# A change to a kernel

A Trainium2 kernel in raw Bass. Each change is traced through the code before it is run; then its result is given, and at the end why.

## The inputs

From the reference program:

~~~python
kernel_name = 'mk_lm_tower_d1_tok_ids1024_r4_0212c5'
~~~

The reference program's inputs, by name, type and shape:

~~~text
x: int32 [64, 128]
L0_tok_level_emb: float32 [32, 256]
L0_attn_Wq: float32 [256, 256]
L0_attn_Wkv: float32 [512, 256]
L0_attn_Wproj: float32 [256, 256]
L0_attn_bproj: float32 [256]
L0_ffn_gate_w: float32 [8, 256]
L0_ffn_gate_b: float32 [8]
L0_ffn_expert_w: float32 [8, 256, 256]
L0_ffn_expert_b: float32 [8, 256]
~~~

## The kernel

This version passes the check below. Parts that the changes do not touch are left out, as marked.

~~~python
from contextlib import ExitStack
import concourse.bass as bass
from concourse import mybir
F32, BF16 = mybir.dt.float32, mybir.dt.bfloat16
I8, I16, I32 = mybir.dt.int8, mybir.dt.int16, mybir.dt.int32
ALU = mybir.AluOpType
ACT = mybir.ActivationFunctionType
AX = mybir.AxisListType
B, N, C = 64, 128, 256
L, H, D = 32, 16, 16
E, K = 8, 2
SCALE_EMB, EPS = 0.15, 1e-5
OPEN, CLOSE = (40, 91, 123), (41, 93, 125)
QF = 16.0
KC = C // 128
H4 = H // 4
YT = E // 2
GB = 8
NG = B // GB
GS = 32
NT = NG * GS // 128
# ... lines 22 to 25 left out
ROUNDS = GB // 2
FAR = 4096.0
def layer_kernel(nc, x, emb, wqT, wkT, wvT, wpT, bproj, gwT, gb, ew, eb, out, lev_dram):
    ctx = ExitStack()
    with ctx:
        def sb(name, shape, dt=F32):
            return ctx.enter_context(nc.sbuf_tensor(name, shape, dt))
        def sem(name):
            return ctx.enter_context(nc.semaphore(name))
        part_i = sb("part_i", [128, 1], I32)
        part_bits = sb("part_bits", [128, 5], I32)
# ... lines 37 to 46 stand in the diff
        ident = sb("ident", [128, 128], BF16)
# ... lines 48 to 60 stand in the diff
        w_f = {n: sb(f"w{n}_f", [128, KC, C]) for n in "kqvp"}
        w_8 = {n: sb(f"w{n}_8", [128, KC, C], I8) for n in "kqvp"}
        w_b = {n: sb(f"w{n}_b", [128, KC, C], BF16) for n in "kqvp"}
# ... lines 64 to 68 left out
        delta = sb("delta", [B, N])
        scan_in = sb("scan_in", [B, N, 2])
        scan_out = sb("scan_out", [B, N, 2])
        lev = sb("lev", [B, N], BF16)
        sid = sb("sid", [B, N], BF16)
# ... lines 74 to 79 stand in the diff
        deep = sb("deep", [1, 1], I32)
        levT = sb("levT", [128, B], BF16)
        onehot = sb("onehot", [128, 4, L, 16], BF16)
# ... lines 83 to 89 stand in the diff
        cnt2 = sb("cnt2", [128, NT, L], BF16)
        levB = sb("levB", [128, NT, GB * N], BF16)
        pick = sb("pick", [128, NT, GB, N])
# ... lines 93 to 95 left out
        xq = sb("xq", [L, C], BF16)
        xqT4 = sb("xqT4", [128, KC, 4, L], BF16)
        q8 = sb("q8", [128, KC, L], I8)
        k8 = sb("k8", [128, KC, L], I8)
# ... lines 100 to 108 stand in the diff
        ext = sb("ext", [128, NT, H, L])
        den = sb("den", [128, NT, H])
        rden = sb("rden", [128, NT, H])
        p16 = sb("p16", [128, NT, H, L], I16)
        pc = sb("pc", [128, NT, H, L], BF16)
        pcT = sb("pcT", [128, NT, H4, 128], BF16)
        z8 = sb("z8", [128, NT, KC, 128], I8)
        zq = sb("zq", [128, NT, KC, 128], BF16)
        st2 = sb("st2", [128, NT, 6])
# ... lines 118 to 124 stand in the diff
        lgm = sb("lgm", [128, NT, E])
        gt = sb("gt", [128, NT, E, E], BF16)
# ... lines 127 to 141 left out
        ps = ctx.enter_context(nc.psum_tensor("ps", [128, 8, 512], F32))
        bank = [ps[:, i, :] for i in range(8)]
# ... lines 144 to 146 left out
        ps_v = bank[5][:, 256:512]
        ps_levT = bank[3][:, 0:B // 2].bitcast(BF16)
        ps_cnt = bank[4][:, 0:16]
        ps_off = bank[5][0:B, 0:128]
        ps_end = bank[5][0:B, 128:129]
        ps_deep = bank[7][0:1, 128:129]
        ps_cntB = bank[6][0:B, 0:L]
        ps_s = bank[7][:, 0:128].rearrange("p (h l) -> p h l", h=4)
        ps_l = bank[5][:, 0:S]
        ps_cnt2 = bank[6][:, 0:NT * L].rearrange("p (t l) -> p t l", t=NT)
        ps_ex = ps[:, 0:4, 0:S]
        ps_pT = [bank[4 + half][:, 0:128].bitcast(BF16).rearrange("p (i s) -> p i s", i=2) for half in range(2)]
        ps_z = [bank[6 + t][:, 0:KC * 128].rearrange("p (k s) -> p k s", k=KC) for t in range(NT)]
        ps_h = [bank[t][:, 0:C] for t in range(NT)]
        ps_xT = [[bank[b][:, 0:128] for b in banks] for banks in ((2, 3), (3, 5))]
# ... lines 162 to 164 left out
        Y_BANK = (6, 2, 7, 6, 7, 1, 6, 7)
# ... lines 166 to 168 left out
        gw_in, gb_in, eb_in = sem("gw_in"), sem("gb_in"), sem("eb_in")
        ew_in = [sem(f"ew_in{n}") for n in range(YT)]
        lev_out, stored = sem("lev_out"), sem("stored")
        levB_in = [sem(f"levB_in{t}") for t in range(NT)]
# ... lines 173 to 179 stand in the diff
        hb_ready, selF_ready = sem("hb_ready"), sem("selF_ready")
        ve1_ready, xq_ready, xqT_ready = sem("ve1_ready"), sem("xq_ready"), sem("xqT_ready")
        lev_ready, used_ready, flag_ready, sid_ready = (
# ... lines 183 to 196 stand in the diff
        kept_ready, gsum_ready, grec_ready = sem("kept_ready"), sem("gsum_ready"), sem("grec_ready")
        w8_ready = {n: sem(f"w{n}8_ready") for n in "kqvp"}
        wb_ready = {n: sem(f"w{n}b_ready") for n in "kqvp"}
        kb_ready, s8_ready, s16_ready, pcT_ready = sem("kb_ready"), sem("s8_ready"), sem("s16_ready"), sem("pcT_ready")
# ... lines 201 to 206 stand in the diff
        xqT_ps, k_ps, q_ps, v_ps = sem("xqT_ps"), sem("k_ps"), sem("q_ps"), sem("v_ps")
        levT_ps, off_ps, deep_ps, cnt_ps, cntB_ps = (
            sem("levT_ps"), sem("off_ps"), sem("deep_ps"), sem("cnt_ps"), sem("cntB_ps"))
        s_ps, l_ps, cnt2_ps, ex_ps, pT_ps, z_ps = (
            sem("s_ps"), sem("l_ps"), sem("cnt2_ps"), sem("ex_ps"), sem("pT_ps"), sem("z_ps"))
        h_ps, xT_ps, lg_ps, gT_ps, bias_ps, y_ps, o_ps = (
# ... lines 213 to 220 left out
        WARM = 2, 2
# ... lines 222 to 271 left out
        def _(pool):
            p = nc.gpsimd
# ... lines 274 to 285 stand in the diff
                                channel_multiplier=-1).then_inc(below_half, 1)
            for i, m in enumerate((below, upto)):
# ... lines 288 to 308 stand in the diff
                    p.tensor_tensor(rs2[:, t:t + 1], ve2[:, t:t + 1], mhalf[:, :], ALU.pow).then_inc(rs2_ready, 1)
            one_block(0)
            pool.wait_ge(deep_ready, 1)
            more = pool.value_load(deep[0:1, 0:1], min_val=0, max_val=B)
# ... lines 313 to 318 left out
        def _(act):
# ... lines 320 to 325 left out
            def to_bf16(n):
                act.wait_ge(w8_ready[n], 1)
                a.activation(w_b[n][:, :, :], w_8[n][:, :, :], ACT.Copy, scale=1 / QF).then_inc(wb_ready[n], 1)
# ... lines 329 to 335 left out
            a.activation(kb[:, :, :], k8[:, :, :], ACT.Copy, scale=1 / QF).then_inc(kb_ready, 1)
            act.wait_ge(q_ps, 1)
            a.activation(q8[:, :, :], ps_q, ACT.Copy, scale=QF).then_inc(q8_ready, 1)
            act.wait_ge(q8_ready, 1)
            a.activation(qb[:, :, :], q8[:, :, :], ACT.Copy, scale=1 / QF).then_inc(qb_ready, 1)
            to_int8("v")
            act.wait_ge(s_ps, 1)
            a.activation(s8[:, :, :], ps_s, ACT.Copy, scale=D ** -0.5 * QF).then_inc(s8_ready, 1)
            act.wait_ge(s8_ready, 1)
            a.activation(sb16[:, :, :], s8[:, :, :], ACT.Copy).then_inc(s16_ready, 1)
            def one_block(blk):
                first = isinstance(blk, int)
                act.wait_ge(ex_ps, blk + 1)
                for t in range(NT):
                    a.activation(ex[:, t].rearrange("p (i h) l -> p i (h l)", i=H4),
                                 ps_ex[:, :, 128 * t:128 * t + 128], ACT.Exp, scale=1 / QF).then_inc(ex_ready, 1)
                if first:
                    to_bf16("v")
# ... lines 354 to 360 stand in the diff
                        a.activation(pcT[:, t, 2 * half:2 * half + 2], ps_pT[half], ACT.Copy).then_inc(pcT_ready, 1)
                def values(t):
# ... lines 363 to 365 left out
                    a.activation(zq[:, t], z8[:, t], ACT.Copy, scale=1 / QF).then_inc(zq_ready, 1)
                def transposed(t):
                    for k in range(KC):
# ... lines 369 to 375 stand in the diff
                    a.activation(gateT[:, t], ps_gT[t], ACT.Copy).then_inc(gateT_ready, 1)
                def exponentials(t):
                    act.wait_ge(top_ready, NT * blk + t + 1)
                    a.activation(exg[:, t], lgm[:, t], ACT.Exp).then_inc(exg_ready, 1)
                def move(t, r):
                    for i in range(QG):
                        n = QG * (ROUNDS * t + r) + i
                        if by_act(n):
                            act.wait_ge(o_ps, n + 1)
                            b0 = GB * (QG * t + i) + 2 * r
                            a.activation(stage[:, b0:b0 + 2, :].rearrange("p b c -> p (b c)"), x_bank(t, r, i),
                                         ACT.Copy).then_inc(act_staged, 1)
                heads_down(0, range(1))
# ... lines 389 to 408 stand in the diff
            act.wait_ge(deep_ready, 1)
            more = act.value_load(deep[0:1, 0:1], min_val=0, max_val=B)
# ... lines 411 to 416 left out
        def _(dve):
            v = nc.vector
            done = [0]
            def mark(ins):
                done[0] += 1
                ins.then_inc(dve_s, 1)
                return done[0]
            def need(n):
# ... lines 425 to 444 stand in the diff
            need(d1)
            d2 = mark(v.scalar_tensor_tensor(delta[:, :], tok91[:, :], float(OPEN[1]), delta[:, :], ALU.is_equal, ALU.add))
            need(s1)
            s2 = mark(v.bn_aggr(mv1[:, :], st1[:, :]))
            need(d2)
            d3 = mark(v.scalar_tensor_tensor(delta[:, :], tok[:, :], float(CLOSE[0]), delta[:, :], ALU.is_equal, ALU.subtract))
            need(s2)
# ... lines 452 to 467 left out
            v.tensor_scalar(used[:, :], lev_max[:, 0:1].broadcast_to([B, 128]), 1.0, None, ALU.add).then_inc(used_ready, 1)
            dve.wait_ge(xqT_ps, 1)
            v.tensor_copy(xqT4[:, :, :, :], ps_xqT.rearrange("p k (a l) -> p k a l", a=1)
# ... lines 471 to 508 stand in the diff
                    dve.wait_ge(next_rows, 4 * blk)
                    owners(blk)
                if first:
# ... lines 512 to 517 left out
                if first:
                    dve.wait_ge(cnt_ps, 1)
                    v.tensor_tensor(cnt[:, :, :], ps_cnt.rearrange("p (a j) -> p a j", a=1).broadcast_to([128, 4, 16]),
                                    mask_v[:, :].rearrange("p (g a) -> p g a", a=1).broadcast_to([128, 4, 16]),
                                    ALU.mult).then_inc(cnt_ready, 1)
                    dve.wait_ge(bp_in, 16)
# ... lines 524 to 529 stand in the diff
                def probabilities(t):
                    n = NT * blk + t + 1
                    c = cnt2[:, t:t + 1, :].broadcast_to([128, H, L])
                    if t == 0:
# ... lines 534 to 561 stand in the diff
                                    .broadcast_to([128, H4, 4, D]), ALU.mult).then_inc(v_ready, 1)
# ... lines 563 to 569 stand in the diff
                    dve.wait_ge(st2_ready, NT * blk + t + 1)
                    if not first:
                        v.memset(tick[0:1, 0:1], 0.0)
# ... lines 573 to 580 stand in the diff
                        dve.wait_ge(levB_in[t], 16 * QG)
                    v.tensor_scalar(pick[:, t].rearrange("p j n -> p (j n)")[:, at], levB[:, t, at], lev_p[:, :], None,
                                    ALU.is_equal).then_inc(pick_ready, 1)
                def gating(t):
# ... lines 585 to 617 left out
                def combine(t, n):
                    s = YT * t + n
                    dve.wait_ge(y_ps, SLOTS * blk + s + 1)
                    for odd in range(2):
                        e = 2 * n + odd
                        at, y, g = acc[:, t, odd, :], bank[Y_BANK[s]][:, odd * C:(odd + 1) * C], gate_x[:, t, e:e + 1]
                        if e == 0:
                            dve.wait_ge(gate_ready, 2 * (NT * blk + t + 1))
                            ins = v.tensor_scalar(at, y, g, None, ALU.mult)
                        elif e == 1:
                            dve.wait_ge(h1_ready, NT * blk + t + 1)
                            ins = v.scalar_tensor_tensor(at, y, g, h1[:, t], ALU.mult, ALU.add)
                        else:
                            dve.wait_ge(y_read, E * (NT * blk + t) + e - 1)
                            if e == E - 2:
                                dve.wait_ge(biased, NT * blk + t + 1)
                            ins = v.scalar_tensor_tensor(at, y, g, at, ALU.mult, ALU.add)
                        ins.then_inc(y_read, 1)
# ... lines 636 to 643 left out
                def move(t, r):
                    for i in range(QG):
                        n = QG * (ROUNDS * t + r) + i
                        if first and by_act(n):
                            continue
                        dve.wait_ge(o_ps, MOVES * blk + n + 1)
                        b0 = GB * (QG * t + i) + 2 * r
                        at = stage[:, b0:b0 + 2, :].rearrange("p b c -> p (b c)")
                        if first:
                            v.tensor_copy(at, x_bank(t, r, i)).then_inc(dve_staged, 1)
                        else:
# ... lines 655 to 661 stand in the diff
                gating(0)
# ... lines 663 to 688 stand in the diff
            dve.wait_ge(deep_ready, 1)
            more = dve.value_load(deep[0:1, 0:1], min_val=0, max_val=B)
# ... lines 691 to 696 left out
        @block.tensor
        def _(pe):
# ... lines 699 to 705 stand in the diff
            pe.wait_ge(xq_ready, 1)
            for k in range(KC):
                ins = nc.tensor.transpose(ps_xqT[:, k, :], xq[:, k * 128:(k + 1) * 128], ident[0:L, 0:L])
# ... lines 709 to 714 left out
            for w, o, done in (("k", ps_k, k_ps), ("q", ps_q, q_ps)):
                pe.wait_ge(wb_ready[w], 1)
                for m in range(KC):
                    for k in range(KC):
                        ins = mm(o[:, m, :], w_b[w][:, k, m * 128:(m + 1) * 128], xqT4[:, k, 0, :],
                                 start=(k == 0), stop=(k == KC - 1))
                ins.then_inc(done, 1)
            def counts(j0, j1):
                for j in range(j0, j1):
# ... lines 724 to 741 stand in the diff
                if not first:
                    pe.wait_ge(dve_staged, DVE_MOVES + MOVES * (blk - 1))
                rows = bsel[:, :, :].rearrange("p g s -> p (g s)")
# ... lines 745 to 763 left out
                for t in range(NT):
                    ins = mm(ps_cnt2[:, t, :], rows[:, 128 * t:128 * t + 128], cntB[:, :], start=True, stop=True)
                ins.then_inc(cnt2_ps, 1)
                def embedded(t):
                    mm(ps_h[t], selF[:, 128 * t:128 * t + 128], hb[:, :], start=True, stop=False, skip_group_check=True)
                if first:
                    pe.wait_ge(hb_ready, 1)
                pe.wait_ge(selF_ready, blk + 1)
# ... lines 772 to 789 stand in the diff
                                                  pc[:, t, 4 * i:4 * i + 4, :].rearrange("p h l -> p (h l)"), ident[:, :])
                        if i % 2:
                            ins.then_inc(pT_ps, 1)
# ... lines 793 to 822 stand in the diff
                        pe.wait_ge(gw_in, 16)
                    for k in range(KC):
# ... lines 825 to 830 stand in the diff
                    if first and t == 0:
                        pe.wait_ge(eb_in, 16)
                    pe.wait_ge(gateT_ready, NT * blk + t + 1)
                    mm(ps_bias[t], gateT[:, t], ebs[:, :], start=True, stop=True).then_inc(bias_ps, 1)
                def experts(t, n, ks=range(KC)):
                    s = YT * t + n
                    before = [m for m in range(s) if Y_BANK[m] == Y_BANK[s]]
                    if before and 0 in ks:
                        pe.wait_ge(y_read, E * NT * blk + 2 * (before[-1] + 1))
                    if s == 5 and 0 in ks:
                        pe.wait_ge(h1_ready, NT * (blk + 1))
                    if first and t == 0:
                        pe.wait_ge(ew_in[n], 16)
                    for k in ks:
                        if n == 0:
                            pe.wait_ge(xT_ready, KC * (NT * blk + t) + k + 1)
                        ins = mm(bank[Y_BANK[s]], xT[:, t, k, :], ews[:, n, k, :], start=(k == 0), stop=(k == KC - 1))
                    if KC - 1 in ks:
                        ins.then_inc(y_ps, 1)
                def expand(t, r):
# ... lines 851 to 862 left out
                    for half in range(2):
                        for i in range(QG):
                            q = slice(32 * i, 32 * i + 32)
                            ins = mm(x_bank(t, r, i)[:, half * C:(half + 1) * C], pick[q, t, 2 * r + half, :],
                                     res[q, t, :], start=True, stop=True)
# ... lines 868 to 908 stand in the diff
            more = pe.value_load(deep[0:1, 0:1], min_val=0, max_val=B)
            with pe.If(more > 0):
# ... lines 911 to 944 left out
~~~

## The check

Each version is built for the chip and then run in the instruction-level simulator with its race detector on. The run must end, and the outputs must be finite and agree with the reference within bounds. A version can fail by a data race, a semaphore race, a deadlock, NaN or inf, wrong values, a read of memory that it has not written, or a refusal by the build. The simulator fills memory that was never written with NaN and refuses most reads of bytes that still belong to an earlier tile.

## Change 1, to the kernel above

~~~diff
--- before.py
+++ after.py
@@ -37,10 +37,11 @@
         part_f = sb("part_f", [128, 5])
         lev_s = sb("lev_s", [128, 1])
         lev_p = sb("lev_p", [128, 1])
+        turn = sb("turn", [B, 1])
         last = sb("last", [B, 1])
         col = sb("col", [128, 128])
         scol = sb("scol", [128, NG, GS])
-        gcol = [sb(f"gcol_{i}", [B, NG, GS], BF16) for i in range(3)]
+        gcol = sb("gcol", [B, NG, GS])
         ones = sb("ones", [128, 128], BF16)
         below = [sb(f"below_{i}", [B, B], BF16) for i in range(2)]
         upto = [sb(f"upto_{i}", [B, B], BF16) for i in range(2)]
@@ -48,13 +49,12 @@
         identF = sb("identF", [128, 128])
         lower = sb("lower", [128, E, E], BF16)
         mask_v = sb("mask_v", [128, 4], BF16)
-        mask_k = sb("mask_k", [128, 8], BF16)
+        mask_k = sb("mask_k", [128, 2], BF16)
         rep = sb("rep", [128, L], BF16)
         zeros = sb("zeros", [B, 2 * N])
         mhalf = sb("mhalf", [128, 1])
         lev_table = sb("lev_table", [128, 1, L, 16], BF16)
         tick = sb("tick", [1, 1])
-        warm_up = sb("warm_up", [128, 512], BF16)
         tok = sb("tok", [B, N], I32)
         emb_s = sb("emb_s", [L, C])
         bp = sb("bp", [L, C])
@@ -74,6 +74,7 @@
         lev_max = sb("lev_max", [B, 1])
         used = sb("used", [B, 128], BF16)
         off = sb("off", [B, 1])
+        start = sb("start", [B, 1])
         end = sb("end", [B, 1])
         offB = sb("offB", [B, 128], BF16)
         deep_flag = sb("deep_flag", [B, 1], BF16)
@@ -83,7 +84,6 @@
         cnt = sb("cnt", [128, 4, 16], BF16)
         cntB = sb("cntB", [B, L], BF16)
         past = sb("past", [B, NG, GS], BF16)
-        begun = sb("begun", [B, NG, GS], BF16)
         bsel = sb("bsel", [B, NG, GS], BF16)
         lsel = sb("lsel", [128, S], BF16)
         selF = sb("selF", [L, S])
@@ -100,9 +100,15 @@
         v8 = sb("v8", [128, C], I8)
         qb = sb("qb", [128, KC, L], BF16)
         kb = sb("kb", [128, KC, L], BF16)
-        k_blk = sb("k_blk", [128, KC, 8, L], BF16)
+        k_blk = sb("k_blk", [128, KC, 2, L], BF16)
         v_blk = sb("v_blk", [128, H4, 4, D], BF16)
         hb = sb("hb", [L, C])
+        hb_copy = sb("hb_copy", [L, C])
+        hb_mean = sb("hb_mean", [L, 1])
+        hbc = sb("hbc", [L, C])
+        wp_sum = sb("wp_sum", [128, KC])
+        wp_mean = sb("wp_mean", [128, KC])
+        mean_parts = sb("mean_parts", [128, 2, KC], BF16)
         s8 = sb("s8", [128, 4, L], I8)
         sb16 = sb("sb16", [128, 4, L], BF16)
         ex = sb("ex", [128, NT, H, L])
@@ -118,7 +124,6 @@
         mv2 = sb("mv2", [128, NT, 2])
         ve2 = sb("ve2", [128, NT])
         rs2 = sb("rs2", [128, NT])
-        xc = sb("xc", [128, NT, C])
         xT = sb("xT", [128, NT, KC, 128])
         lg = sb("lg", [128, NT, E])
         ntop = sb("ntop", [128, NT])
@@ -173,7 +178,8 @@
         part_ready, col_ready, mhalf_ready = sem("part_ready"), sem("col_ready"), sem("mhalf_ready")
         scan_const, ones_ready = sem("scan_const"), sem("ones_ready")
         below_half, below_ready = sem("below_half"), sem("below_ready")
-        table_ready, scol_ready, gcol_step = sem("table_ready"), sem("scol_ready"), sem("gcol_step")
+        table_ready, scol_ready, gcol_ready = sem("table_ready"), sem("scol_ready"), sem("gcol_ready")
+        onehot2_ready = sem("onehot2_ready")
         rs1_ready, rs2_ready = sem("rs1_ready"), sem("rs2_ready")
         dve_s = sem("dve_s")
         ident_ready, identF_ready = sem("ident_ready"), sem("identF_ready")
@@ -183,14 +189,14 @@
             sem("lev_ready"), sem("used_ready"), sem("flag_ready"), sem("sid_ready"))
         levT_ready, onehot_ready, cnt_ready = sem("levT_ready"), sem("onehot_ready"), sem("cnt_ready")
         deep_ready, k_blk_ready, v_ready = sem("deep_ready"), sem("k_blk_ready"), sem("v_ready")
-        past_ready, begun_ready, bsel_ready, lsel_ready = (
-            sem("past_ready"), sem("begun_ready"), sem("bsel_ready"), sem("lsel_ready"))
+        past_ready, bsel_ready, lsel_ready = sem("past_ready"), sem("bsel_ready"), sem("lsel_ready")
+        tok_done, hi_ready, parts_ready = sem("tok_done"), sem("hi_ready"), sem("parts_ready")
         ext_ready, den_ready, rden_ready, p16_ready, pc_ready = (
             sem("ext_ready"), sem("den_ready"), sem("rden_ready"), sem("p16_ready"), sem("pc_ready"))
-        pick_ready, ve2_ready, xc_ready = sem("pick_ready"), sem("ve2_ready"), sem("xc_ready")
+        pick_ready, ve2_ready = sem("pick_ready"), sem("ve2_ready")
         top_ready, gate_ready, y_read = sem("top_ready"), sem("gate_ready"), sem("y_read")
         res_ready = sem("res_ready")
-        dve_staged, warm_ready, next_rows = sem("dve_staged"), sem("warm_ready"), sem("next_rows")
+        dve_staged, next_rows = sem("dve_staged"), sem("next_rows")
         st2_ready, mv2_ready, lg_ready, ntop_ready, eq_ready, eql_ready, gts_ready, rank_ready = (
             sem("st2_ready"), sem("mv2_ready"), sem("lg_ready"), sem("ntop_ready"), sem("eq_ready"), sem("eql_ready"),
             sem("gts_ready"), sem("rank_ready"))
@@ -201,6 +207,7 @@
         k8_ready, q8_ready, qb_ready, v8_ready = sem("k8_ready"), sem("q8_ready"), sem("qb_ready"), sem("v8_ready")
         offB_ready, half_ready, biased = sem("offB_ready"), sem("half_ready"), sem("biased")
         cntB_ready, cnt2_ready = sem("cntB_ready"), sem("cnt2_ready")
+        hb_mean_ready, hbc_ready = sem("hb_mean_ready"), sem("hbc_ready")
         ex_ready, z8_ready, zq_ready, xT_ready = sem("ex_ready"), sem("z8_ready"), sem("zq_ready"), sem("xT_ready")
         exg_ready, gateT_ready, h1_ready, act_staged = (
             sem("exg_ready"), sem("gateT_ready"), sem("h1_ready"), sem("act_staged"))
@@ -274,12 +281,16 @@
             p.iota(part_i[:, :], pattern=[[0, 1]], base=0, channel_multiplier=1).then_inc(part_ready, 1)
             p.iota(col[:, :], pattern=[[1, 128]], base=0, channel_multiplier=0,
                    allow_small_or_imprecise_dtypes=True).then_inc(col_ready, 1)
-            p.memset(mhalf[:, :], -0.5).then_inc(mhalf_ready, 1)
             p.memset(ones[:, :], 1.0).then_inc(ones_ready, 1)
-            p.memset(warm_up[:, :], 0.0).then_inc(warm_ready, 1)
             p.memset(scan_in[:, :, 1], float(L - 1)).then_inc(scan_const, 1)
             p.memset(zeros[:, :], 0.0).then_inc(scan_const, 1)
+            p.memset(mhalf[:, :], -0.5).then_inc(mhalf_ready, 1)
+            p.iota(lev_table[:, :, :, :], pattern=[[0, 1], [1, L], [0, 16]], base=0, channel_multiplier=0,
+                   allow_small_or_imprecise_dtypes=True).then_inc(table_ready, 1)
+            p.iota(gcol[:, :, :], pattern=[[-GB * int(FAR), NG], [1, GS]], base=0, channel_multiplier=int(FAR),
+                   allow_small_or_imprecise_dtypes=True).then_inc(gcol_ready, 1)
             pool.wait_ge(ones_ready, 1)
+            pool.wait_ge(tok_done, 1)
             o = ones[0:B, 0:B]
             for m, first in ((below, -1), (upto, 0)):
                 p.affine_select(m[0][:, :], o, pattern=[[8, 8], [1, 8]], compare_op=ALU.is_ge, fill=0.0, base=first,
@@ -288,21 +299,16 @@
                 pool.wait_ge(below_half, i + 1)
                 p.affine_select(m[1][:, :], m[0][:, :], pattern=[[-8, 8], [0, 8]], compare_op=ALU.is_ge, fill=0.0, base=0,
                                 channel_multiplier=1).then_inc(below_ready, 1)
-            p.iota(lev_table[:, :, :, :], pattern=[[0, 1], [1, L], [0, 16]], base=0, channel_multiplier=0,
-                   allow_small_or_imprecise_dtypes=True).then_inc(table_ready, 1)
             pool.wait_ge(mhalf_ready, 1)
             pool.wait_ge(ve1_ready, 1)
             p.tensor_tensor(rs1[:, :], ve1[:, :], mhalf[0:L, :], ALU.pow).then_inc(rs1_ready, 1)
-            p.iota(gcol[0][:, :, :], pattern=[[0, NG], [1, GS]], base=0, channel_multiplier=0,
-                   allow_small_or_imprecise_dtypes=True).then_inc(gcol_step, 1)
-            pool.wait_ge(gcol_step, 1)
-            p.affine_select(gcol[1][:, :, :], gcol[0][:, :, :], pattern=[[-8, NG], [0, GS]], compare_op=ALU.is_ge,
-                            fill=-512.0, base=0, channel_multiplier=1).then_inc(gcol_step, 1)
-            pool.wait_ge(gcol_step, 2)
-            p.affine_select(gcol[2][:, :, :], gcol[1][:, :, :], pattern=[[8, NG], [0, GS]], compare_op=ALU.is_ge,
-                            fill=-512.0, base=7, channel_multiplier=-1).then_inc(gcol_step, 1)
             p.iota(scol[:, :, :], pattern=[[0, NG], [1, GS]], base=0, channel_multiplier=0,
                    allow_small_or_imprecise_dtypes=True).then_inc(scol_ready, 1)
+            pool.wait_ge(levT_ready, 1)
+            pool.wait_ge(table_ready, 1)
+            p.tensor_tensor(onehot[:, :, :, 8:16], levT[:, :].rearrange("p (g a j) -> p g a j", g=4, a=1)[:, :, :, 8:16]
+                            .broadcast_to([128, 4, L, 8]), lev_table[:, :, :, 8:16].broadcast_to([128, 4, L, 8]),
+                            ALU.is_equal).then_inc(onehot2_ready, 1)
             def one_block(blk):
                 for t in range(NT):
                     pool.wait_ge(ve2_ready, NT * blk + t + 1)
@@ -354,7 +360,15 @@
                     to_int8("p")
                     act.wait_ge(v_ps, 1)
                     a.activation(v8[:, :], ps_v, ACT.Copy, scale=QF).then_inc(v8_ready, 1)
-                    to_bf16("p")
+                    act.wait_ge(w8_ready["p"], 1)
+                    for k in range(KC):
+                        a.activation(w_b["p"][:, k, :], w_8["p"][:, k, :], ACT.Copy, scale=1 / QF,
+                                     accum_out=wp_sum[:, k:k + 1]).then_inc(wb_ready["p"], 1)
+                    act.wait_ge(hb_ready, 1)
+                    a.activation(hb_copy[:, :], hb[:, :], ACT.Copy, scale=-1 / C, accum_out=hb_mean[:, :])\
+                        .then_inc(hb_mean_ready, 1)
+                    act.wait_ge(hb_mean_ready, 1)
+                    a.activation(hbc[:, :], hb[:, :], ACT.Identity, bias=hb_mean[:, :]).then_inc(hbc_ready, 1)
                 def heads_down(t, halves):
                     for half in halves:
                         act.wait_ge(pT_ps, 2 * (NT * blk + t) + half + 1)
@@ -369,7 +383,7 @@
                         act.wait_ge(xT_ps, KC * (NT * blk + t) + k + 1)
                         a.activation(xT[:, t, k], ps_xT[t][k], ACT.Copy).then_inc(xT_ready, 1)
                 def residual(t):
-                    act.wait_ge(xc_ready, NT * blk + t + 1)
+                    act.wait_ge(st2_ready, NT * blk + t + 1)
                     a.activation(h1[:, t], ps_h[t], ACT.Copy).then_inc(h1_ready, 1)
                 def gates(t):
                     act.wait_ge(gT_ps, NT * blk + t + 1)
@@ -389,20 +403,20 @@
                 values(0)
                 transposed(0)
                 residual(0)
+                heads_down(1, range(2))
                 exponentials(0)
-                heads_down(1, range(2))
                 values(1)
                 gates(0)
                 transposed(1)
                 residual(1)
+                exponentials(1)
                 if first:
                     move(0, 0)
-                exponentials(1)
-                if first:
-                    for r in range(1, ROUNDS):
-                        move(0, r)
+                    move(0, 1)
                 gates(1)
                 if first:
+                    move(0, 2)
+                    move(0, 3)
                     for r in range(ROUNDS):
                         move(1, r)
             one_block(0)
@@ -425,20 +439,23 @@
                 dve.wait_ge(dve_s, n)
             dve.wait_ge(part_ready, 1)
             for n, (value, op) in enumerate(((127, ALU.bitwise_and), (31, ALU.bitwise_and), (5, ALU.logical_shift_right),
-                                             (4, ALU.logical_shift_right), (7, ALU.bitwise_and))):
+                                             (16, ALU.bitwise_and), (7, ALU.bitwise_and))):
                 bits = mark(v.tensor_scalar(part_bits[:, n:n + 1], part_i[:, :], value, None, op))
             need(bits)
             need(mark(v.tensor_copy(part_f[:, :], part_bits[:, :])))
             dve.wait_ge(col_ready, 1)
             v.tensor_scalar(ident[:, :], col[:, :], part_f[:, 0:1], None, ALU.is_equal).then_inc(ident_ready, 1)
-            v.tensor_scalar(last[:, :], part_f[0:B, 4:5], 7.0, FAR, ALU.is_equal, ALU.mult)
+            v.tensor_scalar(turn[:, :], part_f[0:B, 4:5], FAR, None, ALU.mult)
+            v.tensor_scalar(last[:, :], part_f[0:B, 4:5], 7.0, 7 * FAR, ALU.is_equal, ALU.mult)
             v.tensor_copy(lev_s[:, :], part_f[:, 1:2])
             v.tensor_copy(lev_p[:, :], part_f[:, 1:2])
             v.tensor_scalar(mask_v[:, :], col[:, 0:4], part_f[:, 2:3], None, ALU.is_equal)
-            v.tensor_scalar(mask_k[:, :], col[:, 0:8], part_f[:, 3:4], None, ALU.is_equal)
+            v.tensor_scalar(mask_k[:, 0:1], part_f[:, 3:4], 8.0, None, ALU.is_lt)
+            v.tensor_scalar(mask_k[:, 1:2], part_f[:, 3:4], 8.0, None, ALU.is_ge)
             masks = mark(v.tensor_scalar(rep[:, :], col[:, 0:L], part_f[:, 1:2], None, ALU.is_equal))
             dve.wait_ge(tok_in, 16)
             d0 = mark(v.tensor_scalar(tok91[:, :], tok[:, :], ~32, None, ALU.bitwise_and))
+            v.tensor_scalar(last[:, :], last[:, :], turn[:, :], None, ALU.max)
             d1 = mark(v.tensor_scalar(delta[:, :], tok[:, :], float(OPEN[0]), float(1 - L), ALU.is_equal, ALU.add))
             dve.wait_ge(emb_in, 16)
             s1 = mark(v.bn_stats(st1[:, :], emb_s[:, :]))
@@ -471,38 +488,34 @@
                           .broadcast_to([128, KC, 4, L])).then_inc(xqT_ready, 1)
             dve.wait_ge(levT_ps, 1)
             v.tensor_copy(levT[:, :], ps_levT).then_inc(levT_ready, 1)
+            dve.wait_ge(levT_ready, 1)
+            dve.wait_ge(table_ready, 1)
+            v.tensor_tensor(onehot[:, :, :, 0:8], levT[:, :].rearrange("p (g a j) -> p g a j", g=4, a=1)[:, :, :, 0:8]
+                            .broadcast_to([128, 4, L, 8]), lev_table[:, :, :, 0:8].broadcast_to([128, 4, L, 8]),
+                            ALU.is_equal).then_inc(onehot_ready, 1)
             dve.wait_ge(off_ps, 1)
-            v.tensor_copy(off[:, :], ps_off[:, 0:1])
+            v.tensor_scalar(start[:, :], ps_off[:, 0:1], turn[:, :], None, ALU.add)
             o1 = mark(v.tensor_scalar(end[:, :], ps_end, last[:, :], None, ALU.add))
             v.tensor_copy(offB[:, :], ps_off).then_inc(offB_ready, 1)
             need(o1)
             def owners(blk):
                 if isinstance(blk, int):
-                    dve.wait_ge(gcol_step, 3)
-                gc = gcol[2][:, :, :]
-                v.tensor_scalar(past[:, :, :], gc, end[:, 0:1], None, ALU.is_ge).then_inc(past_ready, 1)
-                v.tensor_scalar(begun[:, :, :], gc, off[:, 0:1], None, ALU.is_ge).then_inc(begun_ready, 1)
+                    dve.wait_ge(gcol_ready, 1)
+                v.tensor_scalar(past[:, :, :], gcol[:, :, :], end[:, 0:1], None, ALU.is_ge).then_inc(past_ready, 1)
                 dve.wait_ge(past_ready, blk + 1)
-                dve.wait_ge(begun_ready, blk + 1)
-                v.tensor_tensor(bsel[:, :, :], begun[:, :, :], past[:, :, :], ALU.subtract).then_inc(bsel_ready, 1)
-            def one_hot(j):
-                v.tensor_tensor(onehot[:, :, :, j], levT[:, :].rearrange("p (g a j) -> p g a j", g=4, a=1)[:, :, :, j]
-                                .broadcast_to([128, 4, L, 8]), lev_table[:, :, :, j].broadcast_to([128, 4, L, 8]),
-                                ALU.is_equal).then_inc(onehot_ready, 1)
+                v.scalar_tensor_tensor(bsel[:, :, :], gcol[:, :, :], start[:, 0:1], past[:, :, :], ALU.is_ge, ALU.subtract)\
+                    .then_inc(bsel_ready, 1)
             owners(0)
-            dve.wait_ge(levT_ready, 1)
-            dve.wait_ge(table_ready, 1)
-            one_hot(slice(0, 8))
             dve.wait_ge(kb_ready, 1)
             need(masks)
-            v.tensor_tensor(k_blk[:, :, :, :], kb[:, :, :].rearrange("p k (h l) -> p k h l", h=1).broadcast_to([128, KC, 8, L]),
-                            mask_k[:, :].rearrange("p (k h l) -> p k h l", k=1, l=1).broadcast_to([128, KC, 8, L]),
+            v.tensor_tensor(k_blk[:, :, :, :], kb[:, :, :].rearrange("p k (h l) -> p k h l", h=1).broadcast_to([128, KC, 2, L]),
+                            mask_k[:, :].rearrange("p (k h l) -> p k h l", k=1, l=1).broadcast_to([128, KC, 2, L]),
                             ALU.mult).then_inc(k_blk_ready, 1)
-            one_hot(slice(8, 16))
+            o2 = mark(v.tensor_scalar(off[:, :], start[:, :], turn[:, :], None, ALU.subtract))
             def one_block(blk):
                 first = isinstance(blk, int)
                 if not first:
-                    v.tensor_scalar(off[:, :], off[:, :], float(-GS), None, ALU.add).then_inc(next_rows, 1)
+                    v.tensor_scalar(start[:, :], start[:, :], float(-GS), None, ALU.add).then_inc(next_rows, 1)
                     v.tensor_scalar(end[:, :], end[:, :], float(-GS), None, ALU.add).then_inc(next_rows, 1)
                     v.tensor_scalar(lev_s[:, :], lev_s[:, :], float(-GS), None, ALU.add).then_inc(next_rows, 1)
                     v.tensor_scalar(lev_p[:, :], lev_p[:, :], float(GS), None, ALU.add).then_inc(next_rows, 1)
@@ -524,6 +537,7 @@
                     v.scalar_tensor_tensor(hb[:, :], emb_s[:, :], SCALE_EMB, bp[:, :], ALU.mult, ALU.add).then_inc(hb_ready, 1)
                     dve.wait_ge(cntB_ps, 1)
                     v.tensor_copy(cntB[:, :], ps_cntB).then_inc(cntB_ready, 1)
+                    need(o2)
                     v.tensor_scalar(sid[:, :], scan_out[:, :, 1], off[:, 0:1], None, ALU.add).then_inc(sid_ready, 1)
                 dve.wait_ge(cnt2_ps, blk + 1)
                 v.tensor_scalar(cnt2[:, :, :], ps_cnt2, 1 / QF, None, ALU.mult).then_inc(cnt2_ready, 1)
@@ -534,28 +548,24 @@
                         dve.wait_ge(cnt2_ready, blk + 1)
                     dve.wait_ge(ex_ready, n)
                     v.tensor_tensor(ext[:, t], ex[:, t], c, ALU.mult).then_inc(ext_ready, 1)
-                    if first and t == 0:
-                        v.tensor_scalar(deep_flag[:, :], lev_max[:, :], off[:, 0:1], float(GS), ALU.add, ALU.is_ge)\
-                            .then_inc(flag_ready, 1)
                     dve.wait_ge(ext_ready, n)
                     v.tensor_reduce(den[:, t], ext[:, t], axis=AX.X, op=ALU.add).then_inc(den_ready, 1)
                     dve.wait_ge(den_ready, n)
                     v.reciprocal(rden[:, t], den[:, t]).then_inc(rden_ready, 1)
-                    if t == 1:
-                        row_stats(0)
-                        centre(0)
                     dve.wait_ge(rden_ready, n)
-                    v.tensor_tensor(p16[:, t], ex[:, t], rden[:, t].rearrange("p (h l) -> p h l", l=1)
-                                    .broadcast_to([128, H, L]), ALU.mult).then_inc(p16_ready, 1)
+                    for half in range(2):
+                        hs = slice(half * H // 2, (half + 1) * H // 2)
+                        v.tensor_tensor(p16[:, t, hs], ex[:, t, hs], rden[:, t, hs].rearrange("p (h l) -> p h l", l=1)
+                                        .broadcast_to([128, H // 2, L]), ALU.mult).then_inc(p16_ready, 1)
                 def counted(t):
-                    dve.wait_ge(p16_ready, NT * blk + t + 1)
-                    v.tensor_tensor(pc[:, t], p16[:, t], cnt2[:, t:t + 1, :].broadcast_to([128, H, L]), ALU.mult)\
-                        .then_inc(pc_ready, 1)
+                    for half in range(2):
+                        hs = slice(half * H // 2, (half + 1) * H // 2)
+                        dve.wait_ge(p16_ready, 2 * (NT * blk + t) + half + 1)
+                        v.tensor_tensor(pc[:, t, hs], p16[:, t, hs], cnt2[:, t:t + 1, :].broadcast_to([128, H // 2, L]),
+                                        ALU.mult).then_inc(pc_ready, 1)
                 probabilities(0)
                 counted(0)
                 if first:
-                    dve.wait_ge(deep_ps, 1)
-                    v.tensor_copy(deep[:, :], ps_deep).then_inc(deep_ready, 1)
                     dve.wait_ge(v8_ready, 1)
                     v.tensor_tensor(v_blk[:, :, :, :], v8[:, :].rearrange("p (i b d) -> p i b d", i=H4, b=4),
                                     mask_v[:, :].rearrange("p (i b d) -> p i b d", i=1, d=1)
@@ -563,7 +573,14 @@
                 dve.wait_ge(pT_ps, 2 * NT * blk + 2)
                 v.tensor_copy(pcT[:, 0, 2:4], ps_pT[1]).then_inc(half_ready, 1)
                 if first:
-                    v.tensor_scalar(identF[:, :], col[:, :], part_f[:, 0:1], None, ALU.is_equal).then_inc(identF_ready, 1)
+                    dve.wait_ge(wb_ready["p"], KC)
+                    v.tensor_scalar(wp_mean[:, :], wp_sum[:, :], -1 / C, None, ALU.mult)
+                    v.tensor_scalar(mean_parts[:, 0, :], wp_sum[:, :], -1 / C, None, ALU.mult).then_inc(hi_ready, 1)
+                    v.tensor_scalar(deep_flag[:, :], lev_max[:, :], off[:, 0:1], float(GS), ALU.add, ALU.is_ge)\
+                        .then_inc(flag_ready, 1)
+                    dve.wait_ge(hi_ready, 1)
+                    v.tensor_tensor(mean_parts[:, 1, :], wp_mean[:, :], mean_parts[:, 0, :], ALU.subtract)\
+                        .then_inc(parts_ready, 1)
                 def row_stats(t):
                     dve.wait_ge(h_ps, NT * blk + t + 1)
                     v.bn_stats(st2[:, t], ps_h[t]).then_inc(st2_ready, 1)
@@ -573,8 +590,6 @@
                     v.bn_aggr(mv2[:, t], st2[:, t]).then_inc(mv2_ready, 1)
                     dve.wait_ge(mv2_ready, NT * blk + t + 1)
                     v.tensor_scalar(ve2[:, t:t + 1], mv2[:, t, 1:2], EPS, None, ALU.add).then_inc(ve2_ready, 1)
-                def centre(t):
-                    v.tensor_scalar(xc[:, t], ps_h[t], mv2[:, t, 0:1], None, ALU.subtract).then_inc(xc_ready, 1)
                 def picks(t, half):
                     at = slice(half * GB * N // 2, (half + 1) * GB * N // 2)
                     if first and half == 0:
@@ -655,7 +670,11 @@
                             v.tensor_tensor(at, at, x_bank(t, r, i), ALU.add).then_inc(dve_staged, 1)
                 probabilities(1)
                 counted(1)
-                if first:
+                row_stats(0)
+                if first:
+                    dve.wait_ge(deep_ps, 1)
+                    v.tensor_copy(deep[:, :], ps_deep).then_inc(deep_ready, 1)
+                    v.tensor_scalar(identF[:, :], col[:, :], part_f[:, 0:1], None, ALU.is_equal).then_inc(identF_ready, 1)
                     v.tensor_tensor(lower[:, :, :], col[:, 0:E].rearrange("p (a f) -> p a f", a=1)
                                     .broadcast_to([128, E, E]), col[:, 0:E].rearrange("p (e a) -> p e a", a=1)
                                     .broadcast_to([128, E, E]), ALU.is_lt)
@@ -663,26 +682,25 @@
                 picks(0, 0)
                 combine(0, 0)
                 picks(0, 1)
+                combine(0, 1)
                 row_stats(1)
-                centre(1)
-                combine(0, 1)
                 combine(0, 2)
                 bias(0)
                 combine(0, 3)
                 result(0)
+                gating(1)
                 move(0, 0)
-                gating(1)
                 picks(1, 0)
+                combine(1, 0)
                 move(0, 1)
-                combine(1, 0)
                 picks(1, 1)
                 combine(1, 1)
                 move(0, 2)
                 combine(1, 2)
-                move(0, 3)
                 bias(1)
                 combine(1, 3)
                 result(1)
+                move(0, 3)
                 for r in range(ROUNDS):
                     move(1, r)
             one_block(0)
@@ -699,7 +717,8 @@
             mm = nc.tensor.matmul
             def warm(n, b):
                 for _ in range(n):
-                    mm(bank[b], ident[:, :], warm_up[:, :], start=True, stop=True)
+                    mm(bank[b].rearrange("p (a c) -> p a c", a=4), ident[:, :],
+                       ones[:, :].rearrange("p (a c) -> p a c", a=1).broadcast_to([128, 4, 128]), start=True, stop=True)
             pe.wait_ge(ident_ready, 1)
             pe.wait_ge(lev_ready, 1)
             nc.tensor.transpose(ps_levT, lev[:, :], ident[0:B, 0:B]).then_inc(levT_ps, 1)
@@ -724,18 +743,21 @@
                     ins = mm(ps_cnt[:, j:j + 1], onehot[:, :, :, :].rearrange("p g l j -> p (g l) j")[:, :, j],
                              ones[:, 0:1], start=True, stop=True)
                 return ins
+            pe.wait_ge(onehot_ready, 1)
+            pe.wait_ge(ones_ready, 1)
+            counts(0, 8)
             pe.wait_ge(bsel_ready, 1)
             pe.wait_ge(offB_ready, 1)
             mm(ps_l, offB[:, :], bsel[:, :, :].rearrange("p g s -> p (g s)"), start=True, stop=True).then_inc(l_ps, 1)
-            pe.wait_ge(onehot_ready, 1)
-            counts(0, 8)
             pe.wait_ge(qb_ready, 1)
             pe.wait_ge(k_blk_ready, 1)
-            for i in range(4):
-                ins = mm(ps_s[32 * i:32 * i + 32], qb[:, i // 2, :], k_blk[:, i // 2, 4 * (i % 2):4 * (i % 2) + 4, :],
-                         start=True, stop=True)
+            for k in range(KC):
+                for a in range(4):
+                    i, q = 2 * k + a // 2, slice(32 * a, 32 * a + 32)
+                    ins = mm(ps_s[32 * i:32 * i + 32, 2 * (a % 2):2 * (a % 2) + 2, :], qb[q, k, :], k_blk[q, k, :, :],
+                             start=True, stop=True)
             ins.then_inc(s_ps, 1)
-            pe.wait_ge(onehot_ready, 2)
+            pe.wait_ge(onehot2_ready, 1)
             counts(8, 16).then_inc(cnt_ps, 1)
             def one_block(blk):
                 first = isinstance(blk, int)
@@ -772,18 +794,23 @@
                 pe.wait_ge(ex_ready, NT * (blk + 1))
                 embedded(0)
                 if first:
-                    pe.wait_ge(flag_ready, 1)
-                    mm(ps_deep, deep_flag[:, :], ones[0:B, 0:1], start=True, stop=True).then_inc(deep_ps, 1)
                     pe.wait_ge(wb_ready["v"], 1)
                     for k in range(KC):
                         ins = mm(ps_v, xqT4[:, k, :, :].rearrange("p a l -> p (a l)"), w_b["v"][:, k, :],
                                  start=(k == 0), stop=(k == KC - 1))
                     ins.then_inc(v_ps, 1)
-                    pe.wait_ge(warm_ready, 1)
-                    warm(WARM[0], 4)
+                def embedded_down(t):
+                    if first and t == 0:
+                        pe.wait_ge(hbc_ready, 1)
+                    if t == 1:
+                        pe.wait_ge(lg_ready, NT * blk + 1)
+                    for m in range(KC):
+                        mm(ps_xT[t][m], hbc[:, 128 * m:128 * m + 128], selF[:, 128 * t:128 * t + 128], start=True, stop=False,
+                           skip_group_check=True)
                 def heads_down(t):
-                    pe.wait_ge(pc_ready, NT * blk + t + 1)
                     for i in range(H4):
+                        if i % 2 == 0:
+                            pe.wait_ge(pc_ready, 2 * (NT * blk + t) + i // 2 + 1)
                         if first and t == 0 and i == 2:
                             pe.wait_ge(v8_ready, 1)
                         ins = nc.tensor.transpose(ps_pT[i // 2][:, i % 2, :],
@@ -793,30 +820,32 @@
                 def values(t):
                     pe.wait_ge(pcT_ready, (2 * NT - 1) * blk + 2 * t + 1)
                     pe.wait_ge(half_ready, blk + 1)
-                    if first and t == 0:
-                        pe.wait_ge(v_ready, 1)
-                        pe.wait_ge(deep_ready, 1)
+                    if first:
+                        pe.wait_ge(v_ready, 1) if t == 0 else pe.wait_ge(deep_ready, 1)
                     for i in range(H4):
                         at = 64 * (i % 2)
                         ins = mm(ps_z[t][at:at + 64, i // 2, :], v_blk[:, i].rearrange("p a d -> p (a d)"), pcT[:, t, i, :],
                                  start=True, stop=True)
                     ins.then_inc(z_ps, 1)
-                def project(t):
+                def project_down(t):
                     pe.wait_ge(zq_ready, NT * blk + t + 1)
                     if first and t == 0:
-                        pe.wait_ge(wb_ready["p"], 1)
+                        pe.wait_ge(wb_ready["p"], KC)
+                        pe.wait_ge(parts_ready, 1)
+                    for m in range(KC):
+                        for k in range(KC):
+                            mm(ps_xT[t][m], w_b["p"][:, k, 128 * m:128 * m + 128], zq[:, t, k, :], start=False, stop=False,
+                               skip_group_check=True)
+                        for part in range(2):
+                            for k in range(KC):
+                                ins = mm(ps_xT[t][m], mean_parts[:, part, k:k + 1].broadcast_to([128, 128]), zq[:, t, k, :],
+                                         start=False, stop=(part == 1 and k == KC - 1), skip_group_check=True)
+                        ins.then_inc(xT_ps, 1)
+                def project(t):
                     for k in range(KC):
                         ins = mm(ps_h[t], zq[:, t, k, :], w_b["p"][:, k, :], start=False, stop=(k == KC - 1),
                                  skip_group_check=True)
                     ins.then_inc(h_ps, 1)
-                def transposed(t):
-                    pe.wait_ge(xc_ready, NT * blk + t + 1)
-                    if first and t == 0:
-                        pe.wait_ge(identF_ready, 1)
-                    if t == 1:
-                        pe.wait_ge(xT_ready, KC * (NT * blk + t))
-                    for k in range(KC):
-                        nc.tensor.transpose(ps_xT[t][k], xc[:, t, k * 128:(k + 1) * 128], identF[:, :]).then_inc(xT_ps, 1)
                 def logits(t):
                     pe.wait_ge(xT_ready, KC * (NT * blk + t + 1))
                     if first and t == 0:
@@ -825,6 +854,8 @@
                         ins = mm(ps_lg[t], xT[:, t, k, :], gw[:, k, :], start=(k == 0), stop=(k == KC - 1))
                     ins.then_inc(lg_ps, 1)
                 def gates(t):
+                    if first and t == 0:
+                        pe.wait_ge(identF_ready, 1)
                     pe.wait_ge(gate_ready, 2 * (NT * blk + t) + 1)
                     nc.tensor.transpose(ps_gT[t], gate[:, t], identF[:, :]).then_inc(gT_ps, 1)
                 def bias(t):
@@ -868,41 +899,45 @@
                             if half == 1:
                                 ins.then_inc(o_ps, 1)
                 k0, k1 = range(1), range(1, KC)
+                embedded_down(0)
+                if first:
+                    warm(WARM[0], 4)
                 heads_down(0)
                 values(0)
-                embedded(1)
+                if first:
+                    pe.wait_ge(flag_ready, 1)
+                    mm(ps_deep, deep_flag[:, :], ones[0:B, 0:1], start=True, stop=True).then_inc(deep_ps, 1)
+                    warm(WARM[1], 5)
+                project_down(0)
                 project(0)
-                if first:
-                    warm(WARM[1], 2)
-                transposed(0)
                 experts(0, 0, k0)
+                heads_down(1)
+                experts(0, 0, k1)
                 logits(0)
-                experts(0, 0, k1)
-                heads_down(1)
                 experts(0, 1, k0)
                 values(1)
+                embedded(1)
                 experts(0, 1, k1)
-                gates(0)
+                embedded_down(1)
+                project_down(1)
                 project(1)
                 experts(0, 2, k0)
+                gates(0)
+                experts(0, 2, k1)
                 bias(0)
-                experts(0, 2, k1)
-                experts(0, 3, k0)
-                transposed(1)
-                experts(0, 3, k1)
+                experts(0, 3)
                 logits(1)
                 experts(1, 0, k0)
                 expand(0, 0)
                 experts(1, 0, k1)
-                experts(1, 1, k0)
+                experts(1, 1)
                 expand(0, 1)
-                experts(1, 1, k1)
                 gates(1)
+                experts(1, 2)
                 expand(0, 2)
-                experts(1, 2)
-                expand(0, 3)
                 bias(1)
                 experts(1, 3)
+                expand(0, 3)
                 for r in range(ROUNDS):
                     expand(1, r)
             one_block(0)
~~~

### Trace

1. The diff in order, without judgement.
 - Buffers: adds `turn`, `start`, `hb_copy`, `hb_mean`, `hbc`, `wp_sum`, `wp_mean` and `mean_parts`. `gcol` becomes one fp32 tensor, and `mask_k` and `k_blk` shrink from 8 to 2. `warm_up`, `begun` and `xc` go.
 - Semaphores: adds `gcol_ready`, `onehot2_ready`, `tok_done`, `hi_ready`, `parts_ready`, `hb_mean_ready` and `hbc_ready`. Removes `gcol_step`, `begun_ready`, `xc_ready` and `warm_ready`.
 - Pool: reorders its constants, adds `pool.wait_ge(tok_done, 1)`, builds `gcol` by one iota, and makes half of `onehot`.
 - Scalar: converts `w_b["p"]` in KC parts with sums, makes `hb_mean` and `hbc`, lets `residual` wait on `st2_ready`, and reorders the block.
 - Vector: adds `turn`, a second write of `last`, the new masks, `start`, half-wise probabilities and `mean_parts`. It moves `deep` and `identF` and drops `centre`.
 - Tensor: new warm operand, scores from 32-row slices into bank 7, `embedded_down` and `project_down` into banks 2, 3 and 5, and a new order.

2. Owner selection. `turn` is `(p & 7) * 4096`, and `gcol` is `4096*p - 8*4096*g + s`. For p=13, g=1 this gives 4096*5 + s, and `turn` is 4096*5, so `gcol >= start` compares s with the offset. For g=0 the column is 4096*13 + s. With `last` equal to `turn`, both comparisons are true and `bsel` is 0. For p=15 `last` is 7*4096 in both forms, so the max gives 28672. For p=7 in g=1 the column is 4096*(-1)+s, below both limits, so again 0. The largest magnitude is about 63*4096, which is exact in fp32. The selection closes as correct.

3. Is `last` ordered? `v.tensor_scalar(last[:, :], part_f[0:B, 4:5], 7.0, 7 * FAR, ...)` writes it. Then `lev_s`, `lev_p`, `mask_v`, two `mask_k` writes, `rep` and `d0` follow, and then `v.tensor_scalar(last[:, :], last[:, :], turn[:, :], None, ALU.max)` reads it. No `need(...)` stands between, only `dve.wait_ge(tok_in, 16)`, which waits on a DMA. The Trainium skill, on VectorE's DRAIN, says a same-engine read directly after a write can be stale, and that one intervening Vector op removed the measured staleness. Seven ops intervene here. The values are therefore likely right, while a detector that accepts only semaphores could object. This stays open as a possible race.

4. Who increments each new semaphore?
 - `gcol_ready`: the `gcol` iota, waited at 1.
 - `onehot2_ready`: Pool's tensor_tensor, waited at 1 by PE.
 - `hi_ready`: the `mean_parts[:, 0, :]` write.
 - `parts_ready`: the `mean_parts[:, 1, :]` write.
 - `hb_mean_ready`, `hbc_ready`: the scalar activations.
 - `tok_done`: declared by `sem("tok_done")` and waited by `pool.wait_ge(tok_done, 1)`. No changed line carries `.then_inc(tok_done, ...)`.

5. Could an unprinted line increment `tok_done`? Those lines are untouched, and the name first comes into being in this diff. A reference to it in the earlier kernel would have been to an undeclared name. The Vector token chain is the likely place. There `d0`, `d1`, `d2` and `d3` go through `mark`, whose only increment is `ins.then_inc(dve_s, 1)`, and the new `last` write has no increment at all. Its value therefore stays 0, and the wait for 1 is never met.

6. What stands behind that wait on Pool? The `affine_select` writes of `below` and `upto`, then `p.tensor_tensor(rs1[:, :], ve1[:, :], mhalf[0:L, :], ALU.pow).then_inc(rs1_ready, 1)`, then `scol`, then `onehot[..., 8:16]` with `onehot2_ready`. Further on come `rs2_ready` and the `value_load`. None of them is issued. PE's `pe.wait_ge(onehot2_ready, 1)` before `counts(8, 16)` then has no source either, so `cnt_ps` never rises and Vector stops at `dve.wait_ge(cnt_ps, 1)` at the latest. The normalisation behind `rs1` also lacks its input. The stall holds on every schedule.

7. Scores. With k=0, a=0 and a=1, both matmuls have i=0 and write `ps_s[0:32]` in bank 7, reading partitions 0:32 and 32:64. The head is 8k + 2a + h, as before: for k=1, a=3, i=3 and columns 2:4 give heads 14 and 15. The `& 16` bit with `is_lt` and `is_ge` separates the two 16-row heads in each strip. The arithmetic closes. The bank does not: the Trainium skill's PSUM page says TensorE writes from different row tiles of one tiling mode into one bank × quadrant collide, and no wait separates a=0 from a=1. This is a possible bank conflict. It comes after the `qb` and `k_blk` waits, which depend on `xq`. If `xq` depends on `rs1` (its lines are left out), it is never reached.

8. Centred transposed path. `hbc` is `hb` minus its row mean. `mean_parts` holds the high and low bf16 halves of -sum/C, ordered by `hi_ready`; `wp_mean` is issued before the `hi_ready` instruction on the in-order engine. `project_down` adds the projection and both mean parts onto what `embedded_down` put there with `start=True`. For t=0 the banks are 2 and 3, free after `ex_ready`. For t=1 they are 3 and 5; bank 3 is freed by `lg_ready` 1, since the logits follow `xT_ready`. The two m groups sit in different banks, so one clear does not spoil the other. This closes.

9. Half-wise counts. `p16_ready` and `pc_ready` now rise by 2 per t. For t=1, blk=0, half=1 the wait is 2*(0+1)+1+1 = 4, which is the total. PE waits 3 and then 4 for t=1, so this matches. `wb_ready["p"]` reaches KC=2, and both waiters ask for KC. `deep_ps` comes after `flag_ready` and before `project_down(0)`. Vector issues the flag before `probabilities(1)` and copies `deep` after `row_stats(0)`. PE asks for `deep_ready` only in `values(1)`, after `project(0)`, so there is no cycle there.

10. `warm` reads `ones` repeated four times as bf16, 512 columns in one bank. `pe.wait_ge(ones_ready, 1)` is printed before the block, and the `ones` memset precedes the missing-increment wait on Pool, so this operand is written.

11. Weighing. The wait on `tok_done` has no increment, which is certain on every schedule and blocks Pool before `below`, `upto` and `rs1`. The bank 7 overlap of step 7 probably lies behind that stall. The unsynchronised `last` of step 3 lies before it and stays possible. The run is expected to end with engines waiting for ever.

Verdict before the run: it deadlocks (chance of passing: 3 in 100).

### Result

The version was refused by the build.

~~~text
AssertionError: tensor_tensor on nc.gpsimd: is_equal with in0 dt.bfloat16, in1 dt.bfloat16 and out dt.bfloat16 has no Pool-engine datapath: with a floating-point out the Pool engine runs only pow, or add, subtract and mult on floating-point inputs (neuron-cc: NCC_IBIR766 "the Pool engine only supports pow/add/subtract/mult for float TensorTensor", or NCC_IXCG966 / NCC_IXCG083 when in0 is a 32- or 64-bit integer); use nc.vector.tensor_tensor
  line 977, in kernel: layer_kernel(nc, *args, out, lev_dram)
  line 278, in layer_kernel: @block.gpsimd
  line 309, in _: p.tensor_tensor(onehot[:, :, :, 8:16], levT[:, :].rearrange("p (g a j) -> p g a j", g=4, a=1)[:, :, :, 8:16]
~~~

## Trying a fix

The build stops at Pool's `p.tensor_tensor(onehot[:, :, :, 8:16], ...)`: `is_equal` on `dt.bfloat16` inputs and output, where a floating-point output allows Pool only pow, add, subtract and mult. The change moved this half from Vector. It must be computed on Vector, after `k_blk` as before, and still raise `onehot2_ready`. No other printed Pool `tensor_tensor` compares.

The refusal hides printed faults. Steps 4 to 6 hold: `tok_done` needs a producer, and the final `last` write can supply it. That write also reads `turn` and `last` with no completion wait, so it needs `need(masks)`. Step 7's score matmuls put different row tiles into one bank 7 quadrant without order; counting each on `s_ps` separates them, and Scalar must then wait for all 2 * 4 = 8.

~~~diff
--- before.py
+++ after.py
@@ -305,9 +305,4 @@
             p.iota(scol[:, :, :], pattern=[[0, NG], [1, GS]], base=0, channel_multiplier=0,
                    allow_small_or_imprecise_dtypes=True).then_inc(scol_ready, 1)
-            pool.wait_ge(levT_ready, 1)
-            pool.wait_ge(table_ready, 1)
-            p.tensor_tensor(onehot[:, :, :, 8:16], levT[:, :].rearrange("p (g a j) -> p g a j", g=4, a=1)[:, :, :, 8:16]
-                            .broadcast_to([128, 4, L, 8]), lev_table[:, :, :, 8:16].broadcast_to([128, 4, L, 8]),
-                            ALU.is_equal).then_inc(onehot2_ready, 1)
             def one_block(blk):
                 for t in range(NT):
@@ -346,5 +341,5 @@
             a.activation(qb[:, :, :], q8[:, :, :], ACT.Copy, scale=1 / QF).then_inc(qb_ready, 1)
             to_int8("v")
-            act.wait_ge(s_ps, 1)
+            act.wait_ge(s_ps, 4 * KC)
             a.activation(s8[:, :, :], ps_s, ACT.Copy, scale=D ** -0.5 * QF).then_inc(s8_ready, 1)
             act.wait_ge(s8_ready, 1)
@@ -456,5 +451,6 @@
             dve.wait_ge(tok_in, 16)
             d0 = mark(v.tensor_scalar(tok91[:, :], tok[:, :], ~32, None, ALU.bitwise_and))
-            v.tensor_scalar(last[:, :], last[:, :], turn[:, :], None, ALU.max)
+            need(masks)
+            v.tensor_scalar(last[:, :], last[:, :], turn[:, :], None, ALU.max).then_inc(tok_done, 1)
             d1 = mark(v.tensor_scalar(delta[:, :], tok[:, :], float(OPEN[0]), float(1 - L), ALU.is_equal, ALU.add))
             dve.wait_ge(emb_in, 16)
@@ -512,4 +508,7 @@
                             mask_k[:, :].rearrange("p (k h l) -> p k h l", k=1, l=1).broadcast_to([128, KC, 2, L]),
                             ALU.mult).then_inc(k_blk_ready, 1)
+            v.tensor_tensor(onehot[:, :, :, 8:16], levT[:, :].rearrange("p (g a j) -> p g a j", g=4, a=1)[:, :, :, 8:16]
+                            .broadcast_to([128, 4, L, 8]), lev_table[:, :, :, 8:16].broadcast_to([128, 4, L, 8]),
+                            ALU.is_equal).then_inc(onehot2_ready, 1)
             o2 = mark(v.tensor_scalar(off[:, :], start[:, :], turn[:, :], None, ALU.subtract))
             def one_block(blk):
@@ -755,7 +754,8 @@
                 for a in range(4):
                     i, q = 2 * k + a // 2, slice(32 * a, 32 * a + 32)
-                    ins = mm(ps_s[32 * i:32 * i + 32, 2 * (a % 2):2 * (a % 2) + 2, :], qb[q, k, :], k_blk[q, k, :, :],
-                             start=True, stop=True)
-            ins.then_inc(s_ps, 1)
+                    if k or a:
+                        pe.wait_ge(s_ps, 4 * k + a)
+                    mm(ps_s[32 * i:32 * i + 32, 2 * (a % 2):2 * (a % 2) + 2, :], qb[q, k, :], k_blk[q, k, :, :],
+                       start=True, stop=True).then_inc(s_ps, 1)
             pe.wait_ge(onehot2_ready, 1)
             counts(8, 16).then_inc(cnt_ps, 1)
~~~

Vector accepts the comparison, and it already waits on `levT_ready` and `table_ready` before the first half. Pool's wait now has one increment that depends on no Pool output behind it. The scores count 1 to 8, and Scalar reads only after 8. A left-out wait on `s_ps` could still expect 1. The new bank reuse, the stride-zero `mean_parts` operand and the `accum_out` copies have not yet run, so a further fault remains quite possible. Chance of passing: 60 in 100.

The patched version produced NaN or inf.

~~~text
NonfiniteError: rden has 10752 nonfinite elements, 32.8125%
~~~

### A second try, on top of the first

The refusal is gone and the run passed the waits of step 6, so the first try held; a value fault it hid now shows. `rden` is the reciprocal of `den`, so zero in `den` gives inf, and `den` is zero where a slot has no owner and `cnt2` is zero. The share 32.8125% is 21/64, or 42 of the 128 slots of the tile t=0. Step 2's closing is wrong. For p=7, g=0, `gcol` is 7 * 4096 + s. Both `turn` and the `7 * FAR` in `last` are 7 * 4096, so `past` turns true once s reaches the plain end, and later slots are orphaned. The old `last` added `FAR` there, so that this sequence kept the rest. `last` must therefore be `turn + FAR`, 8 * `FAR`, for the last sequence of each group.

~~~diff
--- before.py
+++ after.py
@@ -442,5 +442,5 @@
             v.tensor_scalar(ident[:, :], col[:, :], part_f[:, 0:1], None, ALU.is_equal).then_inc(ident_ready, 1)
             v.tensor_scalar(turn[:, :], part_f[0:B, 4:5], FAR, None, ALU.mult)
-            v.tensor_scalar(last[:, :], part_f[0:B, 4:5], 7.0, 7 * FAR, ALU.is_equal, ALU.mult)
+            v.tensor_scalar(last[:, :], part_f[0:B, 4:5], 7.0, 8 * FAR, ALU.is_equal, ALU.mult)
             v.tensor_copy(lev_s[:, :], part_f[:, 1:2])
             v.tensor_copy(lev_p[:, :], part_f[:, 1:2])
~~~

For p=7 in its own group, `gcol` stays below 8 * 4096, so the last sequence keeps every slot from its start. In a lower group, as p=15 with g=0, `gcol` is 15 * 4096 + s, above both limits, so `bsel` stays 0. All values are exact in fp32, and no wait changes. The remaining risk lies in the centred path and the reordered banks, whose results this run has not confirmed. Chance of passing: 84 in 100.

The patched version passed the check.

The run confirms the whole patch (not run on a chip), not its hunks singly. It cures the faults but gives up Pool's half of `onehot` and any overlap of the score matmuls. The waits also order different quadrants, as between `a=1` and `a=2`. In the second try, "`last` must therefore be `turn + FAR`" is too strong: the limit only has to clear 7 * 4096 + s for p=7 and stay below p=15's 15 * 4096 + s.

## Why change 1 failed

The deciding rule for the refusal comes from the build's message: Pool takes no tensor_tensor comparison with a floating-point output. The neighbouring Pool `tensor_tensor` for `rs1` uses `ALU.pow`, which it accepts. Before the change, both halves of `onehot` were made on Vector by `one_hot(slice(0, 8))` and `one_hot(slice(8, 16))`, and PE waited for the second increment.

The run of the first try bore out a second fault, in the owner selection. Its rule is arithmetic: every one of the S slots needs an owner, so the last sequence of each group needs a limit above all columns of its own group. Before the change, `last` gave it an extra `FAR` beyond the slot columns. The changed columns already carry 7 * `FAR` for that sequence, so a limit built on the same 7 * `FAR` left no such room.

On a chip. The build refuses this version, so no program exists and nothing reaches a chip.

The trace in hindsight. Step 6 listed "`onehot[..., 8:16]` with `onehot2_ready`" only as work behind a stalled wait. No step checked its operation and dtypes for Pool, though `ALU.is_equal` and the bf16 declarations are printed.

The deadlock of steps 4 to 6 is a further fault. It was never run, because the build refused first, so the stall that step 11 and the verdict expect is not the result; the patched version gives `tok_done` its increment.

Step 2 is false in closing the selection as correct, as the nonfinite `rden` showed. It tested p=7 only in g=1 and never in its own group g=0. If its "7*4096 in both forms" means the old and the new line, that is false too: the old line used `FAR`.

Step 7's collision is supported by the Trainium skill's PSUM page and was not run alone. The patched version orders those matmuls, and it also orders the read of `last` in step 3. No run shows whether the check would have objected to either.

To carry over. When a change moves an elementwise instruction to Pool, check its ALU operation and its input and output dtypes against what Pool accepts before tracing any semaphores. A Pool tensor_tensor comparison with a floating-point output is refused. When a change re-bases a comparison, try the boundary case as well: here, the last sequence in its own group.
